# Retention layer and gated eight-bit-weight feed-forward with normalised residuals

A Trainium2 kernel in Tile, and a series of changes to it. Each change is traced through the code, then its result is given.

Tokens run in blocks of 512 rows, each cut into four sub-blocks of 128. A `Retention` object normalises a block, projects it, scans it along time on the Vector engine and gates it; an `Ffn` object then runs steps `i` over the inner dimension while the next `Retention` objects are prepared between its steps. The generator `round_weights`, advanced by `rounds`, turns staged pieces of the feed-forward weights into eight-bit values in `gate_sb`, `up_sb` and `down_sb`, and a `Splitter` cuts other weights into top, low and diff parts. Matmuls go to PSUM banks whose tags begin with "pa", "pf" and "pd". Semaphores follow from the traced reads and writes, and a tile of a full tag waits until every access of an earlier tile is over.

## The inputs

The reference program's inputs, by name, type and shape:

~~~text
L0_attn_x: float32 [4, 1024, 512]
L0_attn_Wq: float32 [512, 512]
L0_attn_Wv: float32 [512, 512]
L0_attn_Wo: float32 [512, 512]
L0_attn_Wg: float32 [512, 512]
L0_attn_ln_gamma: float32 [512]
L0_attn_ln_beta: float32 [512]
L0_attn_beta: float32 [16]
L0_ffn_gate_w: float32 [512, 1536]
L0_ffn_up_w: float32 [512, 1536]
L0_ffn_down_w: float32 [1536, 512]
L0_ffn_gate_scale: float32 [1536]
L0_ffn_up_scale: float32 [1536]
L0_ffn_down_scale: float32 [512]
~~~

## The kernel

This version passes the check below. Parts that the changes do not touch are left out, as marked.

~~~python
import math
from contextlib import ExitStack
import concourse.bass as bass
import concourse.tile as tile
from concourse import mybir
from concourse.bass import ds, ts
from concourse.masks import make_identity
from concourse._compat import with_exitstack
F32 = mybir.dt.float32
I32 = mybir.dt.int32
F32R = mybir.dt.float32r
F8 = mybir.dt.float8e4
AF = mybir.ActivationFunctionType
ALU = mybir.AluOpType
P = 128
EPS = 1e-5
TINY = 2.0**-126
@with_exitstack
def sandwich(
    ctx: ExitStack,
    tc: tile.TileContext,
    x: bass.AP,
# ... lines 23 to 38 left out
):
    nc = tc.nc
    NT, D = x.shape
    I = gate_w.shape[1]
    NC = D // P
    NI = I // P
    TB = 512
    NS = TB // P
    NB = NT // TB
    Q = 32
    NQ = P // Q
    const = ctx.enter_context(tc.tile_pool(name="const", bufs=1))
    wpool = ctx.enter_context(tc.tile_pool(name="weights", bufs=1))
    xpool = ctx.enter_context(tc.tile_pool(name="x", bufs=2 * NS))
    big = ctx.enter_context(tc.tile_pool(name="big", bufs=1))
    work = ctx.enter_context(tc.tile_pool(name="work", bufs=2))
    small = ctx.enter_context(tc.tile_pool(name="small", bufs=3))
    dram = ctx.enter_context(tc.tile_pool(name="dram", bufs=2 * NS, space=bass.MemoryType.DRAM))
    ps_a = ctx.enter_context(tc.tile_pool(name="ps_a", bufs=1, space=bass.MemoryType.PSUM))
    ps_f = ctx.enter_context(tc.tile_pool(name="ps_f", bufs=2, space=bass.MemoryType.PSUM))
    ps_d = ctx.enter_context(tc.tile_pool(name="ps_d", bufs=1, space=bass.MemoryType.PSUM))
    class InOrder:
        def __init__(self, engine):
            self.engine = engine
# ... lines 63 to 68 left out
    def load_x(t, s, queues):
        xt = xpool.tile([P, D], F32, tag="x", name=f"x_{t}_{s}")
# ... lines 71 to 75 left out
    def load_const(src, cols, name, queue=None):
        t = const.tile([P, cols], F32, tag=name, name=name)
        (queue or sp).dma_start(t, src)
        return t
    def load_square(src, name):
        w = wpool.tile([P, NC, D], F32, tag=name, name=name)
        v = src.rearrange("(c p) f -> p c f", p=P)
        for h in range(2):
            sp.dma_start(w[:, 2 * h : 2 * h + 2, :], v[:, 2 * h : 2 * h + 2, :])
        return w
    beta_sb = load_const(beta, NC, "beta_sb", act)
    wv_sb = load_square(wvT, "wv_sb")
    wq_sb = load_square(wqT, "wq_sb")
    gate_sb = wpool.tile([P, NC, I], F32R, tag="gate_sb", name="gate_sb")
    up_sb = wpool.tile([P, NC, I], F32R, tag="up_sb", name="up_sb")
    down_sb = wpool.tile([P, NI, D], F32R, tag="down_sb", name="down_sb")
    gate_v = gate_w.rearrange("(c p) f -> p c f", p=P)
    up_v = up_w.rearrange("(c p) f -> p c f", p=P)
    down_v = down_w.rearrange("(c p) f -> p c f", p=P)
    PW = 2 * NC * P
    pieces = []
    for h in range(NI // 2):
        pieces += [
            (gate_sb[:, :, ts(h, 2 * P)], gate_v[:, :, ts(h, 2 * P)]),
            (up_sb[:, :, ts(h, 2 * P)], up_v[:, :, ts(h, 2 * P)]),
            (down_sb[:, ts(h, 2), :], down_v[:, ts(h, 2), :]),
        ]
    ident = const.tile([P, P], F32, tag="ident", name="ident")
    make_identity(nc, ident)
    mean_r = const.tile([P, P], F32R, tag="mean_r", name="mean_r")
    mean_w = mean_r.bitcast(F32)
    dve.memset(mean_w, 1.0 / D)
    eps_sb = const.tile([P, 1], F32, tag="eps_sb", name="eps_sb")
    dve.memset(eps_sb, EPS)
    nhalf = const.tile([P, NS], F32, tag="nhalf", name="nhalf")
    dve.memset(nhalf, -0.5)
    carry = const.tile([P, NC], F32, tag="carry", name="carry")
    over = const.tile([P, len(pieces)], F32, tag="over", name="over")
    total = const.tile([P, 1], F32, tag="total", name="total")
    lam = const.tile([P, NC], F32, tag="lam", name="lam")
    act.activation(lam[:, 0:1], eps_sb, AF.Exp)
    def decay():
        act.activation(lam, beta_sb, AF.Exp, scale=-math.log(2.0))
        dve.tensor_scalar(lam, lam, -1.0, 1.0, ALU.mult, ALU.add)
        dve.tensor_scalar(lam, lam, TINY, 1.0, ALU.max, ALU.min)
    def scratch(n):
        t = big.tile([P, 4, PW], F32, tag=f"x1n{n}", name=f"scr_{n}")
        return [t[:, j, :] for j in range(4)]
    s0, s1 = scratch(0), scratch(1)
    eighths = [s1[3].bitcast(F8)[:, ts(k, PW)] for k in range(2)]
    parts = s0 + s1[:3]
    places = [n if n < 4 else 4 + (n - 4) % 3 for n in range(len(pieces))]
    freed_by = [
        max((m for m in range(n) if places[n] == places[m]), default=None)
        for n in range(len(pieces))
    ]
    def as_dst(z, n):
        return z.rearrange("p (a b) -> p a b", a=2 if n % 3 == 2 else NC)
    def load_piece(n):
        sp.dma_start(as_dst(parts[places[n]], n), pieces[n][1])
    def load_next(n):
        for m in range(n + 1, len(pieces)):
            if freed_by[m] == n:
                load_piece(m)
    def round_weights():
        for n in range(len(pieces)):
            w = parts[places[n]]
            if flag is None:
                yield
                act.copy(pieces[n][0], as_dst(w, n))
                load_next(n)
                yield
            else:
                eighth = eighths[n % 2]
                dve.tensor_copy(eighth, w, saturate=False)
                load_next(n)
                yield
                act.activation(pieces[n][0], as_dst(eighth, n), AF.Copy, accum_out=over[:, n : n + 1])
                yield
            yield
    rounding = round_weights()
    def rounds(n):
        for _ in range(n):
            next(rounding, None)
    def pass_over():
        dve.reduce_sum(total, over, mybir.AxisListType.X)
        dve.tensor_scalar(total, total, 0.0, None, ALU.mult)
        bits = total.bitcast(I32)
        dve.tensor_scalar(bits, bits, 0x7F800000, None, ALU.bitwise_and)
        column = dram.tile([P, 1], I32, tag="beyond", name="beyond", bufs=1)
        sp.dma_start(column, bits)
        yield
        row = work.tile([P, TB], I32, tag="ret", name="row")[0:1, :P]
        sp.dma_start(row, column.rearrange("p o -> o p"))
        yield
        dve.tensor_reduce(bits[0:1], row, mybir.AxisListType.X, ALU.max)
        sp.dma_start(flag, bits[0:1])
        yield
    passing = pass_over() if flag is not None else iter(())
    def stats(src, mv):
        st = small.tile([P, 6], F32, tag="st", name="st")
        dve.bn_stats(st, src)
        dve.bn_aggr(mv, st)
    def rstd_in_place(var, n):
        pool.tensor_scalar(var, var, EPS, 1.0, ALU.add, ALU.mult)
        pool.tensor_tensor(var, var, nhalf[:, :n], ALU.pow)
    def moments(src):
        mv = small.tile([P, 2], F32, tag="mv", name="mv")
# ... lines 184 to 186 left out
    def center_scale(dst, src, mv):
        dve.tensor_scalar(dst, src, mv[:, 0:1], mv[:, 1:2], ALU.subtract, ALU.mult)
    def shift_scale(dst, src, mv):
        nb = small.tile([P, 1], F32, tag="nb", name="nb", bufs=1)
# ... lines 191 to 201 left out
    def in_order(bank):
        return bank.rearrange("p (u k) -> p k u", k=2)
# ... lines 204 to 216 left out
    def ps_tile(name, home="pa"):
# ... lines 218 to 222 left out
        return homes[home].tile([P, TB], F32, tag=home, name=name)
# ... lines 224 to 228 left out
    def turn_by_blocks(dst, src, tag, name):
        t = work.tile([P, NQ, NC, Q], F32, tag=tag, name=name)
        dve.transpose(t, src.rearrange("p (c a i) -> p a c i", c=NC, a=NQ))
        m = dram.tile([P, NQ, NC, Q], F32, tag="turn", name=f"m{name}", bufs=3)
# ... lines 233 to 238 left out
    FAST = 2
    H = TB // 2
    LOW = 2.0**-12
    TOP_MASK = -4096
# ... lines 243 to 248 left out
    class Splitter:
# ... lines 250 to 253 left out
        def by_chunk(self, ap):
            return ap.rearrange("p (c f) -> p c f", c=NC)
        def new_room(self):
            room = work.tile([P, 2, D], F32, tag="xn", name="split_room", bufs=1)
            self.room = room[:, 0], room[:, 1]
        def new_slots(self):
            pairs = [
                big.tile([P, 2, TB], F32R, tag="fuse", name=f"slot_{n}", bufs=3) for n in range(2)
            ]
            pairs.append(down_sb[:, NI - 2 : NI, :])
            self.slots = [(self.by_chunk(pair[:, 0]), self.by_chunk(pair[:, 1])) for pair in pairs]
            for w in (gate_sb, up_sb):
                self.slots.append((w[:, :, I - 2 * P : I - P], w[:, :, I - P : I]))
        def copy(self, n):
            k, c = units[n]
            parts = operands.setdefault((k, c), {})
            parts["top"] = dram.tile([P, D], F32, tag=f"top_{k}{c}", name=f"dtop_{k}{c}", bufs=1)
            if k == "o":
                sp.dma_start(parts["top"], woT[ts(c, P), :])
            else:
                src = self.inputs[k].rearrange("(c p) f -> p c f", p=P)[:, :, ts(c, P)]
                sp.dma_start(self.by_chunk(parts["top"]), src)
        def load(self, k):
            w = wpool.tile([P, NC, D], F32R, tag=f"w{k}_sb", name=f"w{k}_units")
            for c in range(NC):
                sp.dma_start(w.bitcast(F32)[:, :, ts(c, P)], self.by_chunk(operands[k, c]["top"]))
            self.raw[k] = w
        def split(self, n):
            k, c = units[n]
            if k == "o":
                w, top = wo_parts["top"].bitcast(F32)[:, c], self.room[n % 2]
                low, diff = wo_parts["low"][:, c], top
            else:
                w, top = self.raw[k].bitcast(F32)[:, :, ts(c, P)], self.by_chunk(self.room[n % 2])
                low, diff = self.slot_of[k, c] = self.slots[len(self.slot_of) % len(self.slots)]
            dve.tensor_scalar(top.bitcast(I32), w.bitcast(I32), TOP_MASK, None, ALU.bitwise_and)
            dve.tensor_tensor(low, w, top, ALU.subtract)
            dve.scalar_tensor_tensor(diff, top, -LOW, low.bitcast(F32), ALU.mult, ALU.add)
            act.activation(low, low.bitcast(F32), AF.Copy, scale=1.0 / LOW)
            self.at_work[n] = {"diff": diff} if k == "o" else {"diff": diff, "low": low}
        def store(self, n):
            k, c = units[n]
            for part, ap in self.at_work.pop(n).items():
                t = dram.tile([P, D], F32, tag=f"{part}_{k}{c}", name=f"d{part}_{k}{c}", bufs=1)
                operands.setdefault((k, c), {})[part] = t
                sp.dma_start(t if k == "o" else self.by_chunk(t), ap if k == "o" else ap.bitcast(F32))
        def part(self, k, c, part):
            if part == "top":
                return self.raw[k][:, :, ts(c, P)]
            return self.slot_of[k, c][("low", "diff").index(part)]
        def keep(self, n):
            k, c = units[n]
            if c == 0:
                room = big.tile([P, 2, NC, D], F32R, tag="x1n0", name="wo_parts")
                wo_parts["top"], wo_parts["low"] = room[:, 0], room[:, 1]
            sp.dma_start(wo_parts["top"].bitcast(F32)[:, c], operands[k, c]["top"])
        times = {
            (0, 1, "end"): "c12", (0, 2, "end"): "c13", (0, 3, "end"): "c14", (0, 4, "end"): "c15",
            (1, 0, "start"): "r w12 w13 w14 w15", (1, 0, "mid"): "s12", (1, 0, "end"): "s13",
            (1, 1, "start"): "k12", (1, 1, "mid"): "k13", (1, 3, "start"): "s14",
            (1, 3, "end"): "s15", (1, 4, "start"): "k14", (1, 4, "end"): "k15",
        }
        def at(self, *when):
            do = {"c": self.copy, "s": self.split, "k": self.store, "w": self.keep}
            for what in self.times.get(when, "").split():
                if what == "r":
                    self.new_room()
                else:
                    do[what[0]](int(what[1:]))
    RING = 4
    fetched, taken, done = [0], [0], [-RING]
    rings = []
    def fetch_weights(count=1):
        done[0] += count
        while fetched[0] < min(done[0] + RING, len(stream)):
            n = fetched[0]
            k, c, part = stream[n]
            if n == 0:
                rings.append(wpool.tile([P, RING, D], F32R, tag="wv_sb", name="w_ring"))
            sp.dma_start(rings[0].bitcast(F32)[:, n % RING], operands[k, c][part])
            fetched[0] += 1
    def next_unit(*what):
# ... lines 336 to 352 left out
    class Retention:
        def new_mids(self):
            if self.mids is None:
                self.mids = wpool.tile([P, 4, 2, H], F32, tag="wg_sb", name=f"mids_{self.t}")
            return self.mids
        def __init__(self, t, xt=None):
            self.t = t
            self.xt = xt or [load_x(t, s, [sp]) for s in range(NS)]
            self.mv = small.tile([P, NS, 2], F32, tag="mv4", name=f"mv4_{t}", bufs=2)
# ... lines 362 to 368 left out
            self.o_rests, self.pt = {}, {}
        def stats(self, s):
            stats(self.xt[s], self.mv[:, s, :])
        def rstd(self, s=None):
            if s is None:
                rstd_in_place(self.mv[:, :, 1], NS)
            else:
                rstd_in_place(self.mv[:, s, 1:2], 1)
        def load_again(self):
            self.xt = [load_x(self.t, s, [sp]) for s in range(NS)]
        def new_xnT(self):
            if self.passes and not self.fast:
                home = down_sb[:, NI // 2 : NI // 2 + NC, :]
                self.xnT = home.rearrange("p a (g c j) -> p (a g) c j", c=NC, j=Q)
                self.low, self.diff = (w[:, :, I // 2 : I // 2 + TB] for w in (gate_sb, up_sb))
            else:
                kind = F32R if self.fast else F32
                self.xnT = big.tile([P, TB // Q, NC, Q], kind, tag="xnT", name=f"xnT_{self.t}")
            self.by_chunk = self.xnT.rearrange("p g c j -> p c g j")
        def shift(self):
            mean, rstd = self.mv[:, :, 0], self.mv[:, :, 1]
            pool.tensor_scalar(mean, mean, -1.0, 1.0, ALU.mult, ALU.mult)
            pool.tensor_tensor(mean, mean, rstd, ALU.mult)
        def norm_x(self, s, shifted=False):
            if self.fast:
                mean, rstd = self.mv[:, s, 0:1], self.mv[:, s, 1:2]
                act.activation(self.xt[s], self.xt[s], AF.Identity, bias=mean, scale=rstd)
                self.x1n[s] = self.xt[s]
                return
            xn = work.tile([P, D], F32, tag="tok", name=f"xn_{self.t}_{s}", bufs=4)
            if shifted:
                mean, rstd = self.mv[:, s, 0:1], self.mv[:, s, 1:2]
                act.activation(xn, self.xt[s], AF.Identity, bias=mean, scale=rstd)
            else:
                center_scale(xn, self.xt[s], self.mv[:, s, :])
            self.x1n[s] = xn
        def turn_x(self, s, home="pa"):
            self.ptx[s] = turn(self.x1n.pop(s), f"ptx_{self.t}_{s}", home)
        def keep_x(self, s, copy=act.copy):
            copy(self.by_chunk[:, :, ts(s, NQ)], self.ptx.pop(s).rearrange("p c (b j) -> p c b j", j=Q))
        def cut_x(self, s):
            x = self.ptx.pop(s)
            self.top[s] = top = work.tile([P, NC, P], F32, tag="tok", name=f"top_{self.t}_{s}", bufs=4)
            dve.tensor_scalar(top.bitcast(I32), x.bitcast(I32), TOP_MASK, None, ALU.bitwise_and)
            act.copy(self.by_chunk[:, :, ts(s, NQ)], top.rearrange("p c (b j) -> p c b j", j=Q))
            dve.tensor_tensor(self.low[:, :, ts(s, P)], x, top, ALU.subtract)
        def part_x(self, s):
            low = self.low[:, :, ts(s, P)].bitcast(F32)
            dve.scalar_tensor_tensor(
                self.diff[:, :, ts(s, P)], low, -1.0 / LOW, self.top.pop(s), ALU.mult, ALU.add
            )
        def flip_x(self, s):
            if s == 0:
                self.m = dram.tile([TB, D], F32, tag="turn_x", name=f"mx_{self.t}", bufs=2)
            if s:
                sq = self.xt[s - 1]
            else:
                sq = work.tile([P, D], F32, tag="tok", name=f"xs_{self.t}_{s}", bufs=4)
# ... lines 427 to 431 left out
        def store_x(self, s):
            sp.dma_start(self.m[ts(s, P), :], self.flipped.pop(s))
        def send_x(self, s):
            self.flip_x(s)
            self.store_x(s)
# ... lines 437 to 449 left out
        def low_of(self, k):
            if k == 0:
                self.low = wpool.tile([P, NC, TB], F32R, tag="wo_sb" if self.t > FAST else "wq_sb", name=f"low_{self.t}")
            if self.t == FAST and k < 2:
                if k == 0:
                    self.tops = work.tile([P, 2, D], F32, tag="xn", name=f"tops_{self.t}", bufs=1)
                top = self.tops[:, k, :]
            elif self.t > FAST and k == NS - 1:
                top = work.tile([P, 2, D], F32, tag="xn", name=f"top_{self.t}_{k}", bufs=1)[:, 0, :]
            elif k == NS - 2:
                top = work.tile([P, D], F32, tag="rstd", name=f"top_{self.t}_{k}", bufs=1)
            else:
                top = work.tile([P, D], F32, tag="ret", name=f"top_{self.t}_{k}")
            self.top[k] = top = top.rearrange("p (c g j) -> p c g j", c=NC, j=Q)
            x = self.quarter(self.xnT, k)
            dve.tensor_scalar(top.bitcast(I32), x.bitcast(I32), TOP_MASK, None, ALU.bitwise_and)
            dve.tensor_tensor(self.quarter(self.low, k), x.bitcast(F32), top, ALU.subtract)
        def diff_of(self, k):
            if k == 0:
                self.diff = wpool.tile([P, NC, TB], F32R, tag="wq_sb" if self.t > FAST else "wo_sb", name=f"diff_{self.t}")
            low = self.quarter(self.low, k).bitcast(F32)
            dve.scalar_tensor_tensor(
                self.quarter(self.diff, k), low, -1.0 / LOW, self.top.pop(k), ALU.mult, ALU.add
            )
        def pass_of(self, bank, k, c, part):
# ... lines 475 to 486 left out
            if self.fast:
                fetch_weights()
        def begin(self, k, c, home):
            bank = self.bank[k, c] = ps_tile(f"p{k}{c}_{self.t}", home)
            self.pass_of(bank, k, c, "top")
            self.pass_of(bank, k, c, "low")
            act.activation(bank, bank, AF.Copy, scale=1.0 + LOW)
        def end(self, k, c):
            bank = self.bank.pop((k, c))
            self.pass_of(bank, k, c, "diff")
            bank = in_order(bank)
            if k == "v":
                if c == 0:
                    self.y = big.tile([P, NC, TB], F32, tag="y", name=f"y_{self.t}")
                start = 0.0 if (self.t * TB) % seq == 0 else carry[:, c : c + 1]
                for h in range(2):
                    y = self.y[:, c, ts(h, H)]
                    dve.tensor_tensor_scan(
                        y, lam[:, c : c + 1].to_broadcast([P, H]), bank[:, h], start,
                        ALU.mult, ALU.add,
                    )
                    start = y[:, H - 1 : H]
                dve.tensor_copy(carry[:, c : c + 1], self.y[:, c, TB - 1 : TB])
            elif k == "q":
                y = self.y
                yc = y[:, c, :].rearrange("p (h f) -> p h f", h=2)
                dve.tensor_tensor(yc, bank, yc, ALU.mult)
                if c == 0:
                    self.sum = work.tile([P, TB], F32, tag="rstd", name=f"ysum_{self.t}", bufs=1)
                elif c == 1:
                    pool.tensor_tensor(self.sum, y[:, 0, :], y[:, 1, :], ALU.add)
                else:
                    pool.tensor_tensor(self.sum, self.sum, y[:, c, :], ALU.add)
            else:
                act.activation(self.new_mids()[:, c], bank, AF.Silu)
        def gap(self, n):
            for what, k, c in gaps.get(n, ()):
                if what == "end":
                    self.end(k, c)
                else:
                    self.begin(k, c, f"pa{c % 2}")
        def mid(self, c):
            return self.new_mids()[:, c].rearrange("p h f -> p (h f)")
        def split_y(self, *chunks):
            if self.y_low is None:
                self.y_low = wpool.tile([P, NC, TB], F32R, tag="wq_sb", name=f"y_low_{self.t}")
# ... lines 533 to 536 left out
        def cut_y(self, *chunks):
            for c in chunks:
                self.y_top[c] = xpool.tile([P, TB], F32R, tag="x", name=f"y_top_{self.t}_{c}")
                top = work.tile([P, TB], F32, tag="ret", name=f"y_cut_{self.t}_{c}")
                y = self.y[:, c, :]
                dve.tensor_scalar(top.bitcast(I32), y.bitcast(I32), TOP_MASK, None, ALU.bitwise_and)
                act.copy(self.y_top[c], top)
        def rest_of_y(self):
            self.y_diff = big.tile([P, NC, TB], F32R, tag="y", name=f"y_diff_{self.t}")
# ... lines 546 to 576 left out
        def v(self, c, home="pa", tokens=slice(None)):
            if c not in self.pv:
                self.pv[c] = ps_tile(f"pv_{self.t}_{c}", home)
            project(self.pv[c], wv_sb, c, [self.by_chunk], tokens)
        def scan(self, c):
            self.ret[c] = ret = work.tile([P, TB], F32, tag="ret", name=f"ret_{self.t}_{c}")
            first = (self.t * TB) % seq == 0
            dve.tensor_tensor_scan(
                ret,
                lam[:, c : c + 1].to_broadcast([P, TB]),
                self.pv.pop(c),
                0.0 if first else carry[:, c : c + 1],
                ALU.mult,
                ALU.add,
            )
            dve.tensor_copy(carry[:, c : c + 1], ret[:, TB - 1 : TB])
# ... lines 593 to 596 left out
        def y_of(self, c):
            if c == 0:
                self.y = big.tile([P, NC, TB], F32, tag="y", name=f"y_{self.t}")
                self.sum = work.tile([P, TB], F32, tag="rstd", name=f"ysum_{self.t}", bufs=1)
            y = self.y
            dve.tensor_tensor(y[:, c, :], self.pq.pop(c), self.ret.pop(c), ALU.mult)
            if c == 1:
                pool.tensor_tensor(self.sum, y[:, 0, :], y[:, 1, :], ALU.add)
            elif c > 1:
                pool.tensor_tensor(self.sum, self.sum, y[:, c, :], ALU.add)
        def halves(self):
            self.hi, self.lo = (
                work.tile([P, TB], F32R, tag="ret", name=f"half_{self.t}") for _ in range(2)
            )
            act.copy(self.hi, self.sum)
            dve.tensor_tensor(self.lo, self.sum, self.hi, ALU.subtract)
# ... lines 613 to 618 left out
        def mean(self):
            self.mu = ps_tile(f"mu_{self.t}", "pa1" if self.fast else "pa")
            self.average(self.mu)
        def center_y(self):
            y = self.y
            self.sum = work.tile([P, TB], F32, tag="rstd", name=f"sqsum_{self.t}", bufs=1)
            for c in range(NC):
                dve.tensor_tensor(y[:, c, :], y[:, c, :], self.mu, ALU.subtract)
                if c == 0:
                    act.activation(self.sum, y[:, 0, :], AF.Square)
                else:
                    sq = work.tile([P, TB], F32, tag="ret", name=f"sq_{self.t}_{c}")
                    act.activation(sq, y[:, c, :], AF.Square)
                    pool.tensor_tensor(self.sum, self.sum, sq, ALU.add)
        def var(self):
            var = ps_tile(f"var_{self.t}", "pa0" if self.fast else "pa")
            self.average(var)
            by_block = "p (b j) -> p b j"
            turned = work.tile([P, TB], F32, tag="ret", name=f"var_{self.t}")
            turned = turned.rearrange(by_block, j=Q)
            dve.transpose(turned, var.rearrange(by_block, j=Q))
            self.column = work.tile([P, TB // Q], F32, tag="ret", name=f"roots_{self.t}")
            act.activation(self.column, turned[:, :, 0], AF.Sqrt, bias=eps_sb)
        def rstd_y(self):
            dve.reciprocal(self.column, self.column)
            self.sum = work.tile([P, TB], F32, tag="rstd", name=f"rstd_{self.t}", bufs=1)
            dve.transpose(
                self.sum.rearrange("p (b j) -> p b j", j=Q),
                self.column.unsqueeze(2).to_broadcast([P, TB // Q, Q]),
            )
        def gate(self, c, home="pa"):
            self.pg[c] = ps_tile(f"pg_{self.t}_{c}", home)
            project(self.pg[c], wg_sb, c, [self.by_chunk])
        def silu(self, c):
            home = big if c == 3 else work
            tag, bufs = ("fuse", 3) if home is big else ("sg", 3)
            self.g[c] = home.tile([P, TB], F32, tag=tag, name=f"g_{self.t}_{c}", bufs=bufs)
            act.activation(self.g[c], self.pg.pop(c), AF.Silu)
        def g_of(self, c, home="pa"):
            self.gate(c, home)
            self.silu(c)
# ... lines 660 to 664 left out
        def gate_y(self, c):
            y = self.y[:, c, :]
            if self.passes:
                g = self.mid(c)
            else:
                g = self.g.pop(c)
            dve.scalar_tensor_tensor(y, y, lnb_sb[:, c : c + 1], g, ALU.add, ALU.mult)
        def z(self, c):
            self.scale_y(c)
            self.gate_y(c)
        def o(self, s, home="pa"):
            self.po[s] = ps_tile(f"po_{self.t}_{s}", home)
            for c in range(NC):
                pe.matmul(
                    self.po[s], self.y[:, c, ts(s, P)], wo_sb[:, c, :],
                    start=(c == 0), stop=(c == NC - 1),
                )
        def o_moments(self, s):
            self.mvo[s] = moments(self.po[s])
        def x1_of(self, s):
            self.x1n[s] = work.tile([P, D], F32, tag="tok", name=f"x1n_{self.t}_{s}", bufs=4)
            center = shift_scale if self.fast else self.center
            to, po = self.x1n[s], self.po.pop(s)
            if self.fast:
                to, po = to.rearrange("p (k u) -> p k u", k=2), in_order(po)
            center(to, po, self.mvo[s])
            pool.tensor_tensor(self.xt[s], self.xt[s], self.x1n[s], ALU.add)
            self.kept[s] = dram.tile([P, D], F32, tag="kept", name=f"kept_{self.t}_{s}")
            sp.dma_start(self.kept[s], self.xt[s])
        def x1_moments(self, s):
            self.mvo[s] = moments(self.xt[s])
        def x1n_of(self, s, center=None):
            (center or self.center)(self.x1n[s], self.xt[s], self.mvo.pop(s))
        def new_x1nT(self):
            home = "x1n1" if self.t else "x1n0"
            self.x1nT = big.tile([P, 2, NC, TB], F32R, tag=home, name=f"x1nT_{self.t}")
        def turn_x1n(self, s, home="pa"):
            self.pt[s] = turn(self.x1n.pop(s), f"pt1_{self.t}_{s}", home)
        def move_x1n(self, s):
            x1n = self.x1n.pop(s)
            dst = x1n.rearrange("p (b c j) -> p b c j", b=NQ, c=NC)
            self.pt[s] = dst.rearrange("p b c j -> p c b j")
            return turn_by_blocks(dst, x1n, "ret", f"xs1_{self.t}_{s}")
# ... lines 708 to 712 left out
        def upper_of(self, s):
            act.copy(self.part(0, s), self.pt[s])
        def rest_of(self, s):
            dve.tensor_tensor(self.part(1, s), self.pt[s], self.part(0, s), ALU.subtract)
            self.pt.pop(s)
    class Ffn:
        def __init__(self, a):
# ... lines 720 to 725 left out
            if self.last:
                self.more = [
                    big.tile([P, 2, 2, TB], F32R, tag=tag, name=f"more_{tag}") for tag in ("xnT", "y")
                ]
        def gate(self, i):
            pg = ps_f.tile([P, TB], F32, tag="pf", name=f"pfg_{self.t}_{i}")
            project(pg, gate_sb, i, self.parts)
            self.g[i] = work.tile([P, TB], F32, tag="sg", name=f"gate_{self.t}_{i}", bufs=3)
            act.activation(self.g[i], pg, AF.Silu, scale=gs_sb[:, i : i + 1])
        def up(self, i):
            self.pu = ps_f.tile([P, TB], F32, tag="pf", name=f"pfu_{self.t}_{i}")
            project(self.pu, up_sb, i, self.parts)
        def fuse(self, i):
# ... lines 739 to 743 left out
            else:
                f = big.tile([P, 2, TB], F32R, tag="fuse", name=f"fuse_{self.t}_{i}", bufs=3)
            act.copy(f[:, 0, :], g)
            self.f[i] = f
        def rest(self, i):
            f = self.f[i]
            dve.tensor_tensor(f[:, 1, :], self.g.pop(i), f[:, 0, :], ALU.subtract)
        def sums(self):
            self.pds = [ps_tile(f"pd_{self.t}_{s}", f"pd{s}") for s in range(NS)]
# ... lines 753 to 761 left out
        def fetch(self, first=0, last=NS):
            for s in range(first, last):
                x1 = xpool.tile([P, D], F32, tag="x", name=f"x1_{self.t}_{s}")
                sp.dma_start(x1, self.kept[s])
                self.x1.append(x1)
        def scale(self, s):
            if s == 0:
                self.mv = small.tile([P, NS, 2], F32, tag="mv4", name=f"mvd_{self.t}", bufs=2)
            self.d[s] = work.tile([P, D], F32, tag="tok", name=f"d_{self.t}_{s}", bufs=4)
# ... lines 771 to 774 left out
            )
        def stats(self, s):
            stats(self.d[s], self.mv[:, s, :])
        def rstd(self, s=None):
            if s is None:
                rstd_in_place(self.mv[:, :, 1], NS)
            else:
                rstd_in_place(self.mv[:, s, 1:2], 1)
        def shift(self):
            mean, rstd = self.mv[:, :, 0], self.mv[:, :, 1]
            pool.tensor_scalar(mean, mean, -1.0, 1.0, ALU.mult, ALU.mult)
            pool.tensor_tensor(mean, mean, rstd, ALU.mult)
# ... lines 787 to 795 left out
        def norm(self, s, center=center_scale):
            center(self.d[s], self.d[s], self.mv[:, s, :])
        def add(self, s, engine=pool):
            if engine is dve and s == NS - 1:
                return self.add_halves(s)
            engine.tensor_tensor(self.d[s], self.d[s], self.x1[s], ALU.add)
            self.store(s)
        def add_halves(self, s):
            for h, queue in enumerate((sp, act)):
                cols = ts(h, D // 2)
                dve.tensor_tensor(self.d[s][:, cols], self.d[s][:, cols], self.x1[s][:, cols], ALU.add)
                queue.dma_start(out[ds(self.t * TB + s * P, P), cols], self.d[s][:, cols])
        def store(self, s):
            sp.dma_start(out[ds(self.t * TB + s * P, P), :], self.d[s])
    def warm(n):
        for _ in range(n):
            pe.matmul(idle, mean_w, mean_w, start=True, stop=True)
    idle = ps_d.tile([P, P], F32, tag="pd0", name="idle")
    splitter = Splitter()
    for n in range(8, 12):
        splitter.copy(n)
    b = Retention(1)
    splitter.load("g")
# ... lines 819 to 826 left out
    a = Retention(0, x_first)
    a.new_xnT()
    warm(14)
    early, later = slice(0, TB // Q // 2), slice(TB // Q // 2, TB // Q)
    a.stats(0)
    a.rstd(0)
    for s in range(NS):
        if s + 1 < NS:
            a.stats(s + 1)
            a.rstd(s + 1)
        a.norm_x(s)
        a.turn_x(s)
        a.keep_x(s)
        if s == 0:
            warm(4)
        if s == 1:
            warm(2)
            a.v(0, "pf", early)
        if s == 3:
            a.v(1, "pf", early)
    decay()
    for n in range(4):
        splitter.copy(n)
    for n in range(2):
        load_piece(n)
    wo_sb = load_square(woT, "wo_sb")
    a.v(0, "pf", later)
    a.scan(0)
    a.v(1, "pf", later)
    a.scan(1)
    b.stats(0)
    a.q(0)
    a.y_of(0)
# ... lines 860 to 862 left out
    a.y_of(1)
    b.stats(3)
    b.rstd()
    b.shift()
    splitter.split(8)
    for s in range(NS):
        b.norm_x(s, True)
    a.v(2, "pf")
    a.scan(2)
    splitter.split(9)
    splitter.store(8)
    a.q(2)
    a.y_of(2)
    splitter.split(10)
    splitter.store(9)
    b.new_xnT()
    b.turn_x(0, "pd0")
    b.turn_x(1, "pd1")
    a.v(3, "pf")
    a.scan(3)
    splitter.load("v")
    for n in range(2, 4):
        load_piece(n)
    for n in range(4, 8):
        splitter.copy(n)
    splitter.store(10)
    b.turn_x(2, "pd2")
    b.turn_x(3, "pd3")
    b.cut_x(0)
    a.q(3)
    splitter.load("q")
    for n in range(4, 7):
        load_piece(n)
    a.y_of(3)
    splitter.split(11)
    b.cut_x(1)
    a.g_of(0, "pf")
    a.mean()
    a.center_y()
    splitter.store(11)
    a.g_of(1, "pf")
    b.cut_x(2)
    b.cut_x(3)
    rounds(3)
    a.g_of(2, "pf")
    splitter.split(0)
    a.gate(3, "pf")
    a.var()
    for s in range(NS):
        b.part_x(s)
    a.rstd_y()
    a.silu(3)
    splitter.store(0)
    for c, home in enumerate(("pa0", "pf", "pf", "pa1")):
        b.begin("g", c, home)
    for c in range(NC):
        a.z(c)
    rounds(3)
    for c in range(NC):
        b.end("g", c)
    splitter.split(1)
    rounds(3)
    a.o(0, "pd0")
    splitter.split(2)
    splitter.store(1)
    a.o_moments(0)
    a.x1_of(0)
    rounds(2)
    a.o(1, "pd1")
    splitter.split(3)
    splitter.store(2)
    a.o_moments(1)
    a.x1_moments(0)
    a.x1_of(1)
    a.x1n_of(0)
    rounds(1)
    a.o(2, "pd2")
    rounds(3)
    splitter.split(4)
    a.o_moments(2)
    a.x1_moments(1)
    a.x1_of(2)
    a.x1n_of(1)
    splitter.store(3)
    a.o(3, "pd3")
    a.new_x1nT()
    b.begin("v", 0, "pf")
    a.turn_x1n(0)
    a.upper_of(0)
    a.o_moments(3)
    a.x1_moments(2)
    a.x1_of(3)
    a.x1n_of(2)
    a.rest_of(0)
    b.begin("v", 1, "pf")
    a.turn_x1n(1)
    a.upper_of(1)
    b.end("v", 0)
    splitter.split(5)
    splitter.store(4)
    b.begin("v", 2, "pd0")
    a.rest_of(1)
    b.end("v", 1)
    a.turn_x1n(2)
    a.upper_of(2)
    b.begin("v", 3, "pd1")
    a.x1_moments(3)
    a.x1n_of(3)
    a.rest_of(2)
    b.end("v", 2)
    splitter.split(6)
    splitter.store(5)
    b.begin("q", 0, "pd2")
    b.end("v", 3)
    b.begin("q", 1, "pd3")
    a.turn_x1n(3)
    a.upper_of(3)
    b.end("q", 0)
    splitter.split(7)
    splitter.store(6)
    a.rest_of(3)
    b.begin("q", 2, "pf")
    b.end("q", 1)
    rounds(3)
    b.begin("q", 3, "pf")
    b.end("q", 2)
    rounds(3)
    b.end("q", 3)
    splitter.store(7)
    rounds(3)
    l = None
    for t in range(NB):
        f, n = Ffn(a), None
        fast = b is not None and b.fast
        for i in range(NI):
# ... lines 998 to 1005 left out
            if n and t and i == 1:
                n.stats(2)
                n.stats(3)
                n.rstd()
                n.shift()
            if l and i == 2:
                for s in range(NS if b else NS // 2):
                    l.scale(s)
            if l and not b and i == 3:
                for s in range(NS // 2, NS):
                    l.scale(s)
            if l and not b and i in (6, 7):
                for s in range(2 * i - 12, 2 * i - 10):
                    l.norm(s)
                    l.add(s)
            if fast and i == 3:
                l.stats(3)
                l.rstd()
                l.shift()
            if t == 0 and i == 4:
                b.z(0)
            if t == 0 and 7 <= i < 11:
                b.x1_moments(i - 7)
            f.gate(i)
            if t == 0 and i in (5, 6):
                n.norm_x(2 * i - 10, True)
                n.norm_x(2 * i - 9, True)
            if fast and i < 7:
                b.gap(3 * i)
            if fast and 7 <= i < 10:
                b.o_gap(3 * i - 21)
            if t == 0 and i == 7:
                n.fetch_x()
            splitter.at(t, i, "start")
            if n and t and i == 2:
                n.store_x(2)
# ... lines 1042 to 1049 left out
            if n and t and i == 8:
                n.low_of(0)
                n.low_of(1)
            if fast and i == 2:
                l.stats(0)
            if fast and i == 6:
                b.gate_y(3)
                b.cut_y(3)
            if t == 0 and i == 1:
                b.halves()
            if t == 0 and i == 3:
                b.var()
            if t == 0 and i == 4:
                b.z(1)
            if t == 0 and i == 5:
# ... lines 1065 to 1078 left out
            if fast and i == 9:
                b.x1_moments(0)
                b.x1_moments(1)
                b.x1n_of(0, shift_scale)
                b.x1n_of(1, shift_scale)
# ... lines 1084 to 1095 left out
            if t == 0 and i == 1:
                b.mean()
                b.center_y()
            if t == 0 and i == 2:
                b.halves()
            if t == 0 and i == 9:
                load = b.move_x1n(2)
                load()
                b.o_moments(3)
            if b and i == (11 if t else 10):
                b.x1n_of(3, center_scale)
            if fast and i == 11:
                f.rest(10)
# ... lines 1109 to 1119 left out
            if fast and i == 4:
                b.halves()
            if fast and i < 6:
                b.gap(3 * i + 1)
# ... lines 1124 to 1139 left out
            if fast and i == 5:
                for s in (2, 3):
                    l.norm_shifted(s)
                    l.add(s)
            if fast and i == 6:
                b.split_y(*range(NC))
            if fast and i == 7:
                b.rest_of_y()
            splitter.at(t, i, "mid")
            if t == NB - 1 and 1 < i < 5:
                next(passing, None)
# ... lines 1151 to 1158 left out
            if n and t and i == 8:
                n.low_of(2)
                n.low_of(3)
            if t == 0 and i in (8, 9):
                n.low_of(2 * i - 16)
                n.low_of(2 * i - 15)
            if t == 0 and i == 10:
                n.diff_of(0)
                n.diff_of(1)
            if fast and i == 10:
                b.x1_moments(2)
                b.x1_moments(3)
                b.x1n_of(2)
                if n:
                    n.diff_of(2)
                    n.diff_of(3)
            if t == 0:
                rounds(3 if i < 6 else 6 if i < 8 else 0)
                if i < 11:
                    f.rest(i)
                if i < 4:
                    n.stats(i)
                if i == 3:
                    n.rstd()
                    n.shift()
            if l and not b and i in (4, 5):
                l.stats(2 * i - 8)
                l.stats(2 * i - 7)
                if i == 5:
                    l.rstd()
            if n and i == 6:
                n.new_xnT()
            if t == 0 and 6 <= i < 10:
                b.x1_of(i - 6)
# ... lines 1193 to 1286 left out
def round_exactly(ctx: ExitStack, tc: tile.TileContext, kept, weights, names):
    nc = tc.nc
    const = ctx.enter_context(tc.tile_pool(name="units", bufs=1))
    neg_low = const.tile([P, 1], F32, tag="neg_low", name="neg_low")
    nc.vector.memset(neg_low, -(2.0**-6))
    low_unit = const.tile([P, 1], F32, tag="low_unit", name="low_unit")
    nc.vector.memset(low_unit, 1.5 * 2.0**14)
    rounded = []
    with tc.tile_pool(name="pieces", bufs=3) as pool:
        for src, name in zip(weights, names):
            dst = kept.tile(list(src.shape), F32, tag=name, name=name)
            for r in range(src.shape[0] // P):
                w = pool.tile([P, src.shape[1]], F32, tag="w", name=f"{name}_w_{r}")
                c = pool.tile([P, src.shape[1]], F32, tag="c", name=f"{name}_c_{r}")
# ... lines 1301 to 1315 left out
def retention_ffn_sandwich(ctx: ExitStack, tc: tile.TileContext, *args):
    nc = tc.nc
    out, seq = args[-2:]
    kept = ctx.enter_context(tc.tile_pool(name="flag", bufs=1, space=bass.MemoryType.DRAM))
    flag = kept.tile([1, 1], I32, tag="flag", name="flag")
    sandwich(tc, *args, flag=flag)
    beyond = nc.values_load(flag, min_val=0, max_val=0x7F800000)
    with tc.If(beyond != 0):
        with tc.tile_pool(name="rounded", bufs=1, space=bass.MemoryType.DRAM) as kept_rounded:
            weights = round_exactly(tc, kept_rounded, args[8:11], ("gate_w8", "up_w8", "down_w8"))
            sandwich(tc, *args[:8], *weights, *args[11:])
def kernel(**inputs):
# ... lines 1328 to 1330 left out
    def given(name):
        return _np.asarray(inputs[name])
    def by_partition(a):
        return a.reshape(-1, P).T
    x = given("L0_attn_x")
    B, L, D = x.shape
# ... lines 1337 to 1355 left out
    for name, a in laid.items():
        a = _np.ascontiguousarray(a)
        arrays[f"in_{name}"] = a
        args.append(nc.dram_tensor(f"in_{name}", a.shape, mybir.dt.from_np(a.dtype), kind="ExternalInput").ap())
    out = nc.dram_tensor("out_0", (B * L, D), F32, kind="ExternalOutput").ap()
# ... lines 1361 to 1365 left out
~~~

## The check

Each version is built for the chip and then run in the instruction-level simulator with its race detector on. The run must end, and the outputs must be finite and agree with the reference within bounds. A version can fail by a data race (a PSUM bank conflict among them), a semaphore race, a deadlock, NaN or inf, wrong values, a read of memory that it has not written, or a refusal by the build. The simulator fills memory that was never written with NaN and refuses most reads of bytes that still belong to an earlier tile. Tile gives a tile its slot at its first write; tiles of one tag take their slots in the order in which the code first writes them, while other ready work may be reordered; a deadlock over slots is found when the kernel is built.

## Change 1, to the kernel above

~~~diff
--- before.py
+++ after.py
@@ -280,7 +280,15 @@
             self.raw[k] = w
         def split(self, n):
             k, c = units[n]
-            if k == "o":
+            if k == "o" and c == 0:
+                w, top, low = wo_sb[:, c], self.room[0], self.room[1]
+                diff = top
+            elif k == "o" and c == 1:
+                w = wo_sb[:, c]
+                top = work.tile([P, D], F32, tag="rstd", name=f"top_o{c}", bufs=1)
+                low = work.tile([P, D], F32, tag="ret", name=f"low_o{c}")
+                diff = top
+            elif k == "o":
                 w, top = wo_parts["top"].bitcast(F32)[:, c], self.room[n % 2]
                 low, diff = wo_parts["low"][:, c], top
             else:
@@ -288,9 +296,10 @@
                 low, diff = self.slot_of[k, c] = self.slots[len(self.slot_of) % len(self.slots)]
             dve.tensor_scalar(top.bitcast(I32), w.bitcast(I32), TOP_MASK, None, ALU.bitwise_and)
             dve.tensor_tensor(low, w, top, ALU.subtract)
-            dve.scalar_tensor_tensor(diff, top, -LOW, low.bitcast(F32), ALU.mult, ALU.add)
-            act.activation(low, low.bitcast(F32), AF.Copy, scale=1.0 / LOW)
-            self.at_work[n] = {"diff": diff} if k == "o" else {"diff": diff, "low": low}
+            m = low.bitcast(F32)
+            dve.scalar_tensor_tensor(diff, top, -LOW, m, ALU.mult, ALU.add)
+            act.activation(low, m, AF.Copy, scale=1.0 / LOW)
+            self.at_work[n] = {"diff": diff} if k == "o" and c > 1 else {"diff": diff, "low": low}
         def store(self, n):
             k, c = units[n]
             for part, ap in self.at_work.pop(n).items():
@@ -306,12 +315,14 @@
             if c == 0:
                 room = big.tile([P, 2, NC, D], F32R, tag="x1n0", name="wo_parts")
                 wo_parts["top"], wo_parts["low"] = room[:, 0], room[:, 1]
-            sp.dma_start(wo_parts["top"].bitcast(F32)[:, c], operands[k, c]["top"])
+            for part in ("top", "low"):
+                if part in operands[k, c]:
+                    sp.dma_start(wo_parts[part].bitcast(F32)[:, c], operands[k, c][part])
         times = {
             (0, 1, "end"): "c12", (0, 2, "end"): "c13", (0, 3, "end"): "c14", (0, 4, "end"): "c15",
-            (1, 0, "start"): "r w12 w13 w14 w15", (1, 0, "mid"): "s12", (1, 0, "end"): "s13",
-            (1, 1, "start"): "k12", (1, 1, "mid"): "k13", (1, 3, "start"): "s14",
-            (1, 3, "end"): "s15", (1, 4, "start"): "k14", (1, 4, "end"): "k15",
+            (0, 6, "end"): "s12", (0, 7, "start"): "k12", (0, 7, "end"): "s13", (0, 8, "start"): "k13",
+            (0, 11, "mid"): "w12 w13 w14 w15", (1, 0, "start"): "r s14", (1, 0, "mid"): "s15",
+            (1, 0, "end"): "k14", (1, 1, "start"): "k15",
         }
         def at(self, *when):
             do = {"c": self.copy, "s": self.split, "k": self.store, "w": self.keep}
@@ -831,10 +842,13 @@
     a.stats(0)
     a.rstd(0)
     for s in range(NS):
-        if s + 1 < NS:
-            a.stats(s + 1)
-            a.rstd(s + 1)
+        for later_s in {0: (1,), 2: (3,)}.get(s, ()):
+            a.stats(later_s)
+            a.rstd(later_s)
         a.norm_x(s)
+        if s == 1:
+            a.stats(2)
+            a.rstd(2)
         a.turn_x(s)
         a.keep_x(s)
         if s == 0:
@@ -907,11 +921,11 @@
     a.g_of(2, "pf")
     splitter.split(0)
     a.gate(3, "pf")
+    a.silu(3)
     a.var()
     for s in range(NS):
         b.part_x(s)
     a.rstd_y()
-    a.silu(3)
     splitter.store(0)
     for c, home in enumerate(("pa0", "pf", "pf", "pa1")):
         b.begin("g", c, home)
@@ -983,7 +997,6 @@
     a.rest_of(3)
     b.begin("q", 2, "pf")
     b.end("q", 1)
-    rounds(3)
     b.begin("q", 3, "pf")
     b.end("q", 2)
     rounds(3)
@@ -1024,7 +1037,7 @@
                 l.shift()
             if t == 0 and i == 4:
                 b.z(0)
-            if t == 0 and 7 <= i < 11:
+            if t == 0 and 7 <= i < 10:
                 b.x1_moments(i - 7)
             f.gate(i)
             if t == 0 and i in (5, 6):
@@ -1102,6 +1115,8 @@
                 load = b.move_x1n(2)
                 load()
                 b.o_moments(3)
+            if t == 0 and i == 10:
+                b.x1_moments(3)
             if b and i == (11 if t else 10):
                 b.x1n_of(3, center_scale)
             if fast and i == 11:
@@ -1159,9 +1174,6 @@
             if n and t and i == 8:
                 n.low_of(2)
                 n.low_of(3)
-            if t == 0 and i in (8, 9):
-                n.low_of(2 * i - 16)
-                n.low_of(2 * i - 15)
             if t == 0 and i == 10:
                 n.diff_of(0)
                 n.diff_of(1)
@@ -1173,14 +1185,19 @@
                     n.diff_of(2)
                     n.diff_of(3)
             if t == 0:
-                rounds(3 if i < 6 else 6 if i < 8 else 0)
+                rounds(3 if 0 < i < 6 else 6 if i < 8 else 0)
                 if i < 11:
                     f.rest(i)
-                if i < 4:
-                    n.stats(i)
-                if i == 3:
+                if 0 < i < 5:
+                    n.stats(i - 1)
+                if i == 4:
                     n.rstd()
                     n.shift()
+                if i == 8:
+                    n.low_of(0)
+                    n.low_of(1)
+                if i in (9, 10):
+                    n.low_of(i - 7)
             if l and not b and i in (4, 5):
                 l.stats(2 * i - 8)
                 l.stats(2 * i - 7)
~~~

The first two wo units are now split straight from wo_sb into room, "rstd" and "ret" tiles during block 0, and keep, rounds, stats and low_of calls are rescheduled. Two things are to be checked: whether every read of block 0's x1nT is issued before keep first writes wo_parts under tag "x1n0", and whether both units' top and low are stored before low_of takes those slots.

`a.x1nT` sits in the one "x1n0" slot, and block 0's `f.gate(i)` and `f.up(i)` read it until step 11. `keep` first writes that tag at `(0, 11, "mid")`, below `f.gate(11)`. A slot passes on only after every traced access of its holder, so the first DMA into `wo_parts` waits for the last projection of block 0. That DMA reads DRAM copies alone and the projections need nothing from it, so the wait ends.

Unit 12 is split at `(0, 6, "end")` into `room[0]` and `room[1]`. `k12` at step 7's start sends both to DRAM, and `n.low_of(0)` takes "xn" at the end of step 8. Unit 13 uses "rstd" and "ret", `k13` opens step 8, and `n.low_of(2)` and `n.low_of(3)` take those tags in steps 9 and 10.

`store` registers "low", so `keep` fills `low[:, 0]` and `low[:, 1]`; splits 14 and 15 write the other two. `wo_sb` is read before `n.diff_of(0)` claims its tag in step 10.

Verdict: it passes the check.

Result: the version passed the check.

## Change 2, on top of change 1

This one passes the check and is taken as given; some later changes start from it.

~~~diff
--- before.py
+++ after.py
@@ -320,7 +320,7 @@
                     sp.dma_start(wo_parts[part].bitcast(F32)[:, c], operands[k, c][part])
         times = {
             (0, 1, "end"): "c12", (0, 2, "end"): "c13", (0, 3, "end"): "c14", (0, 4, "end"): "c15",
-            (0, 6, "end"): "s12", (0, 7, "start"): "k12", (0, 7, "end"): "s13", (0, 8, "start"): "k13",
+            (0, 6, "mid"): "s12", (0, 7, "start"): "k12", (0, 7, "fill"): "s13", (0, 8, "start"): "k13",
             (0, 11, "mid"): "w12 w13 w14 w15", (1, 0, "start"): "r s14", (1, 0, "mid"): "s15",
             (1, 0, "end"): "k14", (1, 1, "start"): "k15",
         }
@@ -894,6 +894,7 @@
     b.turn_x(1, "pd1")
     a.v(3, "pf")
     a.scan(3)
+    rounds(3)
     splitter.load("v")
     for n in range(2, 4):
         load_piece(n)
@@ -925,6 +926,7 @@
     a.var()
     for s in range(NS):
         b.part_x(s)
+    rounds(3)
     a.rstd_y()
     splitter.store(0)
     for c, home in enumerate(("pa0", "pf", "pf", "pa1")):
@@ -961,6 +963,7 @@
     a.o(3, "pd3")
     a.new_x1nT()
     b.begin("v", 0, "pf")
+    b.begin("v", 1, "pf")
     a.turn_x1n(0)
     a.upper_of(0)
     a.o_moments(3)
@@ -968,10 +971,9 @@
     a.x1_of(3)
     a.x1n_of(2)
     a.rest_of(0)
-    b.begin("v", 1, "pf")
+    b.end("v", 0)
     a.turn_x1n(1)
     a.upper_of(1)
-    b.end("v", 0)
     splitter.split(5)
     splitter.store(4)
     b.begin("v", 2, "pd0")
@@ -997,9 +999,10 @@
     a.rest_of(3)
     b.begin("q", 2, "pf")
     b.end("q", 1)
+    rounds(1)
     b.begin("q", 3, "pf")
     b.end("q", 2)
-    rounds(3)
+    rounds(2)
     b.end("q", 3)
     splitter.store(7)
     rounds(3)
@@ -1039,7 +1042,15 @@
                 b.z(0)
             if t == 0 and 7 <= i < 10:
                 b.x1_moments(i - 7)
+            if t == 0 and 7 <= i < 10:
+                splitter.at(t, i, "fill")
+                for k in {8: (0, 1), 9: (2,)}.get(i, ()):
+                    n.low_of(k)
             f.gate(i)
+            if t == 0 and i == 1:
+                b.halves()
+            if t == 0 and 0 < i < 8:
+                rounds(2)
             if t == 0 and i in (5, 6):
                 n.norm_x(2 * i - 10, True)
                 n.norm_x(2 * i - 9, True)
@@ -1068,10 +1079,6 @@
             if fast and i == 6:
                 b.gate_y(3)
                 b.cut_y(3)
-            if t == 0 and i == 1:
-                b.halves()
-            if t == 0 and i == 3:
-                b.var()
             if t == 0 and i == 4:
                 b.z(1)
             if t == 0 and i == 5:
@@ -1109,6 +1116,10 @@
             if t == 0 and i == 1:
                 b.mean()
                 b.center_y()
+            if t == 0 and i == 3:
+                b.var()
+            if t == 0 and i == 10:
+                n.low_of(3)
             if t == 0 and i == 2:
                 b.halves()
             if t == 0 and i == 9:
@@ -1185,7 +1196,7 @@
                     n.diff_of(2)
                     n.diff_of(3)
             if t == 0:
-                rounds(3 if 0 < i < 6 else 6 if i < 8 else 0)
+                rounds({0: 4, 7: 3}.get(i, 1 if i < 7 else 0))
                 if i < 11:
                     f.rest(i)
                 if 0 < i < 5:
@@ -1193,11 +1204,6 @@
                 if i == 4:
                     n.rstd()
                     n.shift()
-                if i == 8:
-                    n.low_of(0)
-                    n.low_of(1)
-                if i in (9, 10):
-                    n.low_of(i - 7)
             if l and not b and i in (4, 5):
                 l.stats(2 * i - 8)
                 l.stats(2 * i - 7)
~~~

## Change 3, on top of change 2

~~~diff
--- before.py
+++ after.py
@@ -1185,6 +1185,9 @@
             if n and t and i == 8:
                 n.low_of(2)
                 n.low_of(3)
+            if t == 0 and i in (8, 9):
+                n.low_of(2 * i - 16)
+                n.low_of(2 * i - 15)
             if t == 0 and i == 10:
                 n.diff_of(0)
                 n.diff_of(1)
@@ -1196,12 +1199,12 @@
                     n.diff_of(2)
                     n.diff_of(3)
             if t == 0:
-                rounds({0: 4, 7: 3}.get(i, 1 if i < 7 else 0))
+                rounds(3 if i < 6 else 6 if i < 8 else 0)
                 if i < 11:
                     f.rest(i)
-                if 0 < i < 5:
-                    n.stats(i - 1)
-                if i == 4:
+                if i < 4:
+                    n.stats(i)
+                if i == 3:
                     n.rstd()
                     n.shift()
             if l and not b and i in (4, 5):
~~~

The change adds n.low_of calls at the end of steps 8 and 9 beside the existing ones, raises the end-of-step rounds counts of steps 1 to 7, and starts n.stats one step earlier. Two things are to be checked: whether self.low and self.top hold all four quarters in live tiles when n.diff_of reads them, and whether the rounds calls advance rounding only over loaded pieces and end harmlessly.

`n` is the third `Retention`, with t equal to `FAST`. `n.low_of(0)` binds a new `self.low` in "wq_sb" and new `self.tops` in "xn", one slot each. It runs at the head and at the end of step 8. The first pair is touched only by the two calls at the head, so its slots pass on when they finish, and the second pair receives quarters 0 and 1 again. Quarter 2 is written twice in step 9, and quarter 3 at the end of step 9 and in step 10, all in that second tile. `n.diff_of(0)` stands below in step 10 and creates `self.diff`, so the other quarters follow it. `self.top` holds the newest tile for each k.

The calls give 27 advances before the loop, 14 after `f.gate` and 30 at step ends: 71 for 54 yields. Pieces 0 to 6 are loaded by `load_piece`; piece m from 7 on is loaded by `load_next(m - 3)`, nine advances before its copy. After the last yield `next(rounding, None)` returns None. Only 24 advances precede `b.end("q", 3)`, and piece 9 over `b.low` is written by advance 29.

Verdict: it passes the check.

Result: the version passed the check.

## Change 4, on top of change 1

~~~diff
--- before.py
+++ after.py
@@ -296,10 +296,9 @@
                 low, diff = self.slot_of[k, c] = self.slots[len(self.slot_of) % len(self.slots)]
             dve.tensor_scalar(top.bitcast(I32), w.bitcast(I32), TOP_MASK, None, ALU.bitwise_and)
             dve.tensor_tensor(low, w, top, ALU.subtract)
-            m = low.bitcast(F32)
-            dve.scalar_tensor_tensor(diff, top, -LOW, m, ALU.mult, ALU.add)
-            act.activation(low, m, AF.Copy, scale=1.0 / LOW)
-            self.at_work[n] = {"diff": diff} if k == "o" and c > 1 else {"diff": diff, "low": low}
+            dve.scalar_tensor_tensor(diff, top, -LOW, low.bitcast(F32), ALU.mult, ALU.add)
+            act.activation(low, low.bitcast(F32), AF.Copy, scale=1.0 / LOW)
+            self.at_work[n] = {"diff": diff} if k == "o" else {"diff": diff, "low": low}
         def store(self, n):
             k, c = units[n]
             for part, ap in self.at_work.pop(n).items():
~~~

The change drops the name m in Splitter.split and makes at_work record only diff for every wo unit, where the first two also recorded low. Two things are to be checked: whether wo_parts["low"][:, c] is written for every c before the output passes read it, and whether the two instructions that used m still read the same F32 view of low.

For units 12 and 13, `split` places `low` outside `wo_parts`: in `self.room[1]` for c = 0 and in a "ret" tile for c = 1. Those values reach `wo_parts` only by way of DRAM. `store` walks `self.at_work.pop(n)` and registers each part in `operands`, and `keep` loads a part only under `if part in operands[k, c]:`. With `at_work[n]` now `{"diff": diff}`, "low" is never registered, so `keep` loads "top" alone for all four c.

Splits 14 and 15 write `wo_parts["low"][:, 2]` and `[:, 3]` directly. Indices 0 and 1 have no writer. `wo_parts` took the "x1n0" slot after `a.x1nT`, a tile of the same size, so those bytes still belong to the remainders that `rest_of` left there. When the output passes issued during block 1's steps read `wo_parts["low"]`, the simulator refuses bytes of the earlier tile. A chip would multiply by stale activations.

The name `m` stood for `low.bitcast(F32)`, and both instructions now spell that expression out. They read the same view, so the arithmetic is unchanged.

Verdict: it reads memory that it has not written, or goes out of bounds.

Result: the version read memory that it had not written, or went out of bounds.

~~~text
RuntimeError: Attempt to read data for sbuf tensor wo_parts_1605 (id: 199) accessed memory that's potentially conflicting with
  - x1nT_0_694 (line 710, id: 101)
~~~

## Change 5, to the kernel above

~~~diff
--- before.py
+++ after.py
@@ -894,30 +894,41 @@
     for n in range(4, 7):
         load_piece(n)
     a.y_of(3)
+    b.rstd()
+    b.shift()
     splitter.split(11)
-    b.cut_x(1)
+    rounds(2)
     a.g_of(0, "pf")
+    for s in range(NS):
+        b.norm_x(s, True)
     a.mean()
     a.center_y()
     splitter.store(11)
+    b.new_xnT()
     a.g_of(1, "pf")
+    b.turn_x(0, "pd0")
+    b.turn_x(1, "pd1")
+    b.cut_x(0)
+    b.cut_x(1)
+    a.gate(2, "pf")
+    b.turn_x(2, "pd2")
+    b.turn_x(3, "pd3")
     b.cut_x(2)
     b.cut_x(3)
+    splitter.split(0)
     rounds(3)
-    a.g_of(2, "pf")
-    splitter.split(0)
+    a.silu(2)
     a.gate(3, "pf")
+    a.silu(3)
+    splitter.store(0)
     a.var()
     for s in range(NS):
         b.part_x(s)
     a.rstd_y()
-    a.silu(3)
-    splitter.store(0)
     for c, home in enumerate(("pa0", "pf", "pf", "pa1")):
         b.begin("g", c, home)
     for c in range(NC):
         a.z(c)
-    rounds(3)
     for c in range(NC):
         b.end("g", c)
     splitter.split(1)
@@ -925,9 +936,9 @@
     a.o(0, "pd0")
     splitter.split(2)
     splitter.store(1)
+    rounds(3)
     a.o_moments(0)
     a.x1_of(0)
-    rounds(2)
     a.o(1, "pd1")
     splitter.split(3)
     splitter.store(2)
~~~

The change inserts b.rstd, b.shift, norm_x, new_xnT, turn_x and cut_x calls around a.g_of, separates gate from silu, and moves several rounds, split and store calls. Two things are to be checked: whether b.mv holds the reciprocal deviation and matching shift whenever b.norm_x reads it, and whether the "tok" slots and "pd" banks are free when the xn, top and turned tiles need them.

Above `splitter.split(8)` the calls `b.rstd()` and `b.shift()` remain. They turn column 1 of `b.mv` from v into r = (v + EPS)^-0.5 and column 0 from m into -m·r. The inserted `b.rstd()` and `b.shift()` work on the same tile with no `b.stats` between. Column 1 becomes q = (r + EPS)^-0.5, and column 0 becomes +m·r·q.

The second `b.norm_x(s, True)` therefore forms q·x + m·r·q where r·x - m·r is wanted: the mean enters with the wrong sign, and the scale is wrong wherever r is not near 1. The later `b.turn_x` and `b.cut_x` calls overwrite `b.xnT` and `b.low` with this, `b.part_x` derives `b.diff` from it, and the "g", "v" and "q" passes of `b` use these three. `b` is `Retention(1)`, so rows 512 to 1023 come out wrong.

The four "tok" slots go from the first xn tiles to the first top, then to the second xn tiles and their tops, each after readers already issued. The first turned tiles in the "pd" banks likewise have no reader left. No wait hangs on later work, so the kernel finishes with wrong values.

Verdict: it gives wrong values.

Result: the version gave wrong values.

~~~text
output 0 (4, 1024, 512): relative error 4.898e-02 (under 2e-2 is asked for); farthest at (0, 741, 92): -5.787546157836914 for -3.0668821334838867
~~~

## Change 6, to the kernel above

~~~diff
--- before.py
+++ after.py
@@ -98,7 +98,10 @@
         pieces += [
             (gate_sb[:, :, ts(h, 2 * P)], gate_v[:, :, ts(h, 2 * P)]),
             (up_sb[:, :, ts(h, 2 * P)], up_v[:, :, ts(h, 2 * P)]),
-            (down_sb[:, ts(h, 2), :], down_v[:, ts(h, 2), :]),
+            (
+                down_sb[:, ts(h, 2), :].rearrange("p a (k u) -> p a u k", k=2),
+                down_v[:, ts(h, 2), :],
+            ),
         ]
     ident = const.tile([P, P], F32, tag="ident", name="ident")
     make_identity(nc, ident)
@@ -131,6 +134,9 @@
     ]
     def as_dst(z, n):
         return z.rearrange("p (a b) -> p a b", a=2 if n % 3 == 2 else NC)
+    def like(z, n):
+        z = as_dst(z, n)
+        return z.rearrange("p a (u k) -> p a u k", k=2) if n % 3 == 2 else z
     def load_piece(n):
         sp.dma_start(as_dst(parts[places[n]], n), pieces[n][1])
     def load_next(n):
@@ -142,7 +148,7 @@
             w = parts[places[n]]
             if flag is None:
                 yield
-                act.copy(pieces[n][0], as_dst(w, n))
+                act.copy(pieces[n][0], like(w, n))
                 load_next(n)
                 yield
             else:
@@ -150,7 +156,7 @@
                 dve.tensor_copy(eighth, w, saturate=False)
                 load_next(n)
                 yield
-                act.activation(pieces[n][0], as_dst(eighth, n), AF.Copy, accum_out=over[:, n : n + 1])
+                act.activation(pieces[n][0], like(eighth, n), AF.Copy, accum_out=over[:, n : n + 1])
                 yield
             yield
     rounding = round_weights()
~~~

The change stores each rounded down piece with its columns deinterleaved, writing through a "p a u k" view of down_sb and reading the source through the new helper like. Two things are to be checked: whether whatever reads the pd sums takes the columns of D in the order down_sb now gives, and whether source and destination views pair each element with its intended column.

`like` reads source column 2u + k as index (u, k), and the new view of `down_sb` writes that index at column 256k + u. Column j of the rounded down weight thus no longer belongs to column j of D: column 1 holds D column 2, and column 256 holds D column 1. Only columns 0 and 511 keep their place. The sums in `pd0` to `pd3` take their columns from `down_sb`, so in the order in which `scale` reads them they are permuted alike.

The diff edits no reader of those sums. `scale` fills `self.d[s]` as it does for a weight in D order, and `add` runs `engine.tensor_tensor(self.d[s], self.d[s], self.x1[s], ALU.add)` column by column. `self.x1[s]` and `out` stand in D order, so 510 of the 512 columns receive a value made from another column's sum.

Both views have the shape 128 × 2 × 256 × 2 and are walked in the same (a, u, k) order, and n % 3 == 2 picks exactly the down pieces. Each element reaches its intended column of `down_sb`; the outputs are still wrong.

Verdict: it gives wrong values.

Result: the version gave wrong values.

~~~text
output 0 (4, 1024, 512): relative error 8.142e-01 (under 2e-2 is asked for); farthest at (0, 963, 320): 5.210723876953125 for -4.4051032066345215
~~~

## Change 7, on top of change 2

~~~diff
--- before.py
+++ after.py
@@ -971,9 +971,10 @@
     a.x1_of(3)
     a.x1n_of(2)
     a.rest_of(0)
-    b.end("v", 0)
+    b.begin("v", 1, "pf")
     a.turn_x1n(1)
     a.upper_of(1)
+    b.end("v", 0)
     splitter.split(5)
     splitter.store(4)
     b.begin("v", 2, "pd0")
@@ -999,10 +1000,10 @@
     a.rest_of(3)
     b.begin("q", 2, "pf")
     b.end("q", 1)
-    rounds(1)
+    rounds(3)
     b.begin("q", 3, "pf")
     b.end("q", 2)
-    rounds(2)
+    rounds(3)
     b.end("q", 3)
     splitter.store(7)
     rounds(3)
~~~

The change adds a b.begin("v", 1, "pf") after a.rest_of(0), moves b.end("v", 0) below a.upper_of(1), and raises two rounds calls to 3. Two things are to be checked: whether the two "pf" slots can serve every bank begun before b.end("v", 0), and whether rounding touches the gate_sb columns holding b.low only after b's last pass reads them.

The "pf" tag has two slots. `b.begin("v", 0, "pf")` takes one and the first `b.begin("v", 1, "pf")` the other. The added call asks for a third bank and rebinds `self.bank["v", 1]`, so the second bank's last access is the `act.activation` of its own `begin`. Its slot passes on after that issued work, and the new bank repeats the top and low passes. Of the five splitter slots, split 5 rewrites that of unit 0 and split 6 that of unit 1. `b.end("v", 0)` still precedes `splitter.split(5)`, and `b.end("v", 1)` precedes `splitter.split(6)`.

Steps run to 11, so I is 1536 and `b.low` occupies `gate_sb` columns 768 to 1279. Each gate piece covers 256 columns, so piece 9 is the first to reach them, at advance 3 × 9 + 2 = 29. The calls before `b.end("q", 3)` now give 3 + 3 + 3 + 3 + 3 + 2 + 1 + 3 + 3 + 3 = 27, which only completes piece 8. Advances 28 to 30 come after that last pass. The total is 57 for 54 yields, and the surplus returns None.

Verdict: it passes the check.

Result: the version passed the check.
